# A change to a kernel

A Trainium2 kernel in raw Bass. Each change is traced through the code before it is run; then its result is given, and at the end why.

## The inputs

From the reference program:

~~~python
kernel_name = 'mk_gnn_resnorm_d4_gnn_r8_3b2ffe'
~~~

The reference program's inputs, by name, type and shape:

~~~text
x: float32 [6250, 256]
src: int32 [100000]
dst: int32 [100000]
edge_type_16: int32 [100000]
edge_type_8: int32 [100000]
L0_gnn_w1: float32 [256, 256]
L0_gnn_b1: float32 [256]
L0_gnn_g1: float32 [256]
L0_gnn_beta1: float32 [256]
L0_gnn_wr: float32 [256, 256]
L0_gnn_br: float32 [256]
L0_gnn_wroot: float32 [256, 256]
L0_gnn_w2: float32 [256, 256]
L0_gnn_b2: float32 [256]
L0_gnn_g2: float32 [256]
L0_gnn_beta2: float32 [256]
L1_gnn_W_rel: float32 [3, 8, 256, 256]
L1_gnn_W_root: float32 [3, 256, 256]
L1_gnn_bias: float32 [3, 256]
L2_gnn_relvectors: float32 [16, 256]
L2_gnn_w_ih: float32 [768, 256]
L2_gnn_w_hh: float32 [768, 256]
L2_gnn_b_ih: float32 [768]
L2_gnn_b_hh: float32 [768]
L3_gnn_W: float32 [256, 256]
L3_gnn_att_src: float32 [4, 64]
L3_gnn_att_dst: float32 [4, 64]
L3_gnn_bias: float32 [256]
L3_gnn_ln_gamma: float32 [256]
L3_gnn_ln_beta: float32 [256]
~~~

## The kernel

This version passes the check below. Parts that the changes do not touch are left out, as marked.

~~~python
from contextlib import ExitStack
import concourse.bass as bass
from concourse import mybir
F32 = mybir.dt.float32
BF16 = mybir.dt.bfloat16
F16 = mybir.dt.float16
I32 = mybir.dt.int32
ALU = mybir.AluOpType
ACT = mybir.ActivationFunctionType
AX = mybir.AxisListType.X
P = 128
N, D, E = 6250, 256, 100000
NT = -(-N // P)
# ... lines 14 to 17 left out
SB = 16
# ... lines 19 to 27 left out
U = 16
HALF = U // 2
MAXCH = (E + NT * (P - 1)) // P
CI = -(-MAXCH // U)
NCH = CI * U
R1, L1 = 8, 3
R2 = 16
RB = R2 + 2
H, F = 4, 64
# ... lines 37 to 41 left out
BIG = float(2 ** 100)
BANKS = 4
SLOTS = 8
OHS = 8
AHEAD = 6
GR = 8
# ... lines 48 to 56 stand in the diff
READY0 = 4
assert 0 < ETAIL <= 32 and EC % NG >= max(POOL_G) and EC // NG == TB - 1
assert NT == TU * TI and NCH == U * CI and U == 2 * GR and NCH % GR == 0
assert all(U * min(t + READY, CI) * NT >= (t + 1) * NCH for t in range(NT)) and CI - READY <= NT
# ... lines 61 to 64 left out
PREP_DVE = {n: k + 1 for k, n in enumerate([
    "base", "src", "w1s", "cvec", "bound", "marks", "bucket", "planes", "diag0", "y_front", "y_back"])}
class Link:
    def __init__(self, eng, sem):
        self.eng, self.sem, self.base, self.n = eng, sem, 0, 0
# ... lines 70 to 78 left out
def program(nc, a, out):
    ctx = ExitStack()
    with ctx:
        def sb(name, shape, dt=F32):
            return ctx.enter_context(nc.sbuf_tensor(name, shape, dt))
        def sem(name):
            return ctx.enter_context(nc.semaphore(name))
        def dram(name, shape, dt=F32):
            return nc.dram_tensor(name, shape, dt, kind="Internal").ap()
        slots_d = dram("slots_d", [P * NCH, 4])
# ... lines 89 to 94 stand in the diff
        A = AY[:, 0:NT * WA].rearrange("p (t d) -> p t d", d=WA)
        Y = AY[:, NT * WA:NT * (WA + D)]
        Y3 = Y[:, :].rearrange("p (t d) -> p t d", d=D)
        edges = sb("edges", [P, 4, NCH], I32)
        edges_f = edges[:, :, :].bitcast(F32)
        g = sb("g", [P, U, D + R2])
        gflat = g[:, :, :].rearrange("p u d -> p (u d)")
        bucket_of = sb("bucket_of", [1, NCH], I32)
        order_of = sb("order_of", [1, NT], I32)
        wt = sb("wt", [P, 4, KD, D])
        rows0 = sb("rows0", [P, 7, D])
# ... lines 106 to 112 stand in the diff
        small = sb("small", [P, 64])
        ps = ctx.enter_context(nc.psum_tensor("ps", [P, 8, 512], F32))
# ... lines 115 to 135 left out
        eflat = edges[:, :, :].rearrange("p w c -> p (w c)").bitcast(F16)
# ... lines 137 to 165 left out
        prow = small[:, 61:62]
# ... lines 167 to 196 left out
        rflat = rows0[:, :, :].rearrange("p k d -> p (k d)")
        gates, hn, inn = rflat[:, 2 * D:4 * D], rflat[:, 4 * D:5 * D], rflat[:, 5 * D:6 * D]
# ... lines 199 to 201 left out
        o3 = KD * D
        att_st = Y[:, o3:o3 + 2 * D].rearrange("p (s d) -> p s d", s=2)
        o3 += 2 * D
        bias3, gamma3, beta3 = (Y[:, o3 + k * D:o3 + (k + 1) * D] for k in range(3))
        o3 += 3 * D
        node_l = Y[:, o3:o3 + NT * 3 * H].rearrange("p (t h) -> p t h", h=3 * H)
# ... lines 208 to 213 stand in the diff
            Y[:, o3 + k * NT * H:o3 + (k + 1) * NT * H].rearrange("p (t h) -> p t h", h=H) for k in range(2))
        o3 += 2 * NT * H
# ... lines 216 to 227 stand in the diff
        parts = Y[:, o3:o3 + kr].bitcast(BF16).rearrange("p (s n) -> p s n", s=2)
        o3 += kr
        pick = Y[0:kr, o3:o3 + GR * H // 2].bitcast(BF16)
        o3 += GR * H // 2
        pick_f = Y[0:kr, o3:o3 + GR * H]
        o3 += GR * H
        lg = Y[:, o3:o3 + GR * 2 * H].rearrange("p (s h) -> p s h", s=GR)
        o3 += GR * 2 * H
        lower = Y[:, o3:o3 + GR * H].rearrange("p (s h) -> p s h", s=GR)
        o3 += GR * H
        red = Y[:, o3:o3 + 4 * H].rearrange("p (s h) -> p s h", s=4)
        o3 += 4 * H
        old_m, fm, f_e, f_x = (Y[:, o3 + 2 * H * k:o3 + 2 * H * (k + 1)] for k in range(4))
        o3 += 8 * H
        assert o3 <= NT * D
# ... lines 243 to 246 left out
        def group_at(k):
            b = k % GBUF
# ... lines 249 to 257 left out
        oflat = oh[:, :, :].rearrange("p s n -> p (s n)")
        spare = [v.bitcast(F16)[:, 0:6 * P].rearrange("p (s k n) -> p s k n", s=2, k=3) for v in (
            oflat, turned[:, :, :].rearrange("p s d -> p (s d)"), rflat[:, 0:2 * D])]
        def lhs(r, k):
            return spare[r // 2][:, r % 2, k, :]
        product_t = oflat.rearrange("p (k d) -> p k d", k=KD)
        b2_row, mu_row, cov, nmu_row = rows0[:, 2, :], rows0[:, 3, :], rows0[:, 4:6, :], rows0[0:1, 6, :]
        br_row = stage[0:1, 1, :]
        w_agg, w_self, w_out = wt[:, 0], wt[:, 1], wt[:, 3]
        shift_rows, cturned0 = wt[0:R17, 2, 0, :], wt[0:R17, 2, 1, 0:P]
        active, active_t, y_tile, y_sq = (rows0[:, k, :] for k in range(3, 7))
        affine = rflat[:, 3 * D:5 * D]
        diagonals = turned[:, :, :].rearrange("p s d -> p (s d)").rearrange("p (k n) -> p k n", k=4)
        stats0 = rflat[:, 5 * D:5 * D + 12].rearrange("p (t s) -> p t s", s=6)
        mv0 = rflat[:, 5 * D + 12:5 * D + 16].rearrange("p (t s) -> p t s", s=2)
# ... lines 273 to 277 left out
        s_ident = sem("s_ident")
# ... lines 279 to 282 left out
        s_w0 = sem("s_w0")
        s_vec0 = sem("s_vec0")
# ... lines 285 to 291 stand in the diff
        s_ohc = sem("s_ohc")
        s_ohp = sem("s_ohp")
# ... lines 294 to 309 left out
        s_x1 = sem("s_x1")
        s_stage = {k: sem(f"s_stage{k}") for k in range(2, NPH)}
# ... lines 312 to 318 stand in the diff
        s_x = sem("s_x")
        s_g = [sem(f"s_g{k}") for k in range(U)]
        s_oh = sem("s_oh")
        s_mm = sem("s_mm")
        s_add = sem("s_add")
        s_wrel = [sem(f"s_wrel{k}") for k in range(L1)]
# ... lines 325 to 329 left out
        s_quarter = sem("s_quarter")
        s_quarter_out = [sem(f"s_quarter_out{k}") for k in range(4)]
# ... lines 332 to 342 left out
        s_att_row = sem("s_att_row")
        s_att_out = sem("s_att_out")
        s_coef = sem("s_coef")
        s_own_in = [sem(f"s_own_in{n}") for n in range(3)]
        s_share = sem("s_share")
# ... lines 348 to 361 stand in the diff
        s_maxed = sem("s_maxed")
        s_dm = sem("s_dm")
# ... lines 364 to 369 left out
        s_mm3 = sem("s_mm3")
# ... lines 371 to 374 left out
        mat0 = ["L0_gnn_w1", "L0_gnn_wr", "L0_gnn_wroot", "L0_gnn_w2"]
        vec0 = [(g1c, "L0_gnn_g1"), (beta1c, "L0_gnn_beta1"), (b1c, "L0_gnn_b1"), (g2c, "L0_gnn_g2"), (beta2c, "L0_gnn_beta2")]
# ... lines 377 to 382 stand in the diff
            return ps[:, j % SLOTS // 2, j % 2 * D:(j % 2 + 1) * D]
        def all_rows(v):
            return v.rearrange("(o d) -> o d", o=1).broadcast_to([P, v.shape[0]])
        def over_tiles(v):
            return v.rearrange("p (o d) -> p o d", o=1).broadcast_to([P, NT, D])
        def tile_at(v, t, width=D):
            return v[:, bass.ds(t, 1), 0:width].rearrange("p o d -> p (o d)")
# ... lines 390 to 396 left out
        def buckets_of(engine, i):
            _, values = nc.values_load_multi_w_load_instructions(
                bucket_of[0:1, bass.ds(U * i, U)], engines=(engine,), min_val=0, max_val=NT - 1,
                skip_runtime_bounds_check_because="a bucket's number counts which of NT - 1 ends lie before a chunk")
            return values
        def bucket_by_size(engine, t):
            _, values = nc.values_load_multi_w_load_instructions(
                order_of[0:1, bass.ds(t, 1)], engines=(engine,), min_val=0, max_val=NT - 1,
                skip_runtime_bounds_check_because="the buckets' numbers in another order")
            return values[0]
        def beside_sweep(eng, trip, dense, ready=READY):
# ... lines 408 to 410 left out
            for i in range(ready + 1, CI):
                trip(i, i - ready, i - ready - 1)
            for v in range(CI - ready, NT + 1):
# ... lines 414 to 438 left out
        def _(sp):
            for k, v in enumerate(edge_in):
                sp.dma_start(edges[:, k, 0:EC], v[0:P * EC].rearrange("(p e) -> p e", e=EC)).then_inc(s_edge_in, 16)
# ... lines 442 to 446 left out
            sp.dma_start(slots_d.rearrange("(p q c) w -> p q (c w)", p=P, q=4),
                         blank.rearrange("p (o c) -> p o c", o=1).broadcast_to([P, 4, NCH])).then_inc(s_blank_d, 16)
            for k, n in enumerate(mat0):
                sp.dma_start(nat0[:, k], a[n].rearrange("(b p) d -> p b d", p=P)).then_inc(s_w0, 16)
            sp.dma_start(b2_row, all_rows(a["L0_gnn_b2"])).then_inc(s_vec0, 16)
# ... lines 452 to 471 left out
            sp.dma_start(bias1, a["L1_gnn_bias"].rearrange("(o l) d -> o l d", o=1).broadcast_to([P, L1, D]))\
                .then_inc(s_rel_out[1], 16)
            def store_rel(i, b, t):
                sp.wait_ge(s_rel_dve, 1 + 2 * (t + 1))
                sp.wait_ge(s_rel_act, 1 + 2 * (t + 1))
                sp.dma_start(rel_d[0].rearrange("(r n) d -> n r d", r=R1)[bass.ds(t * P, P), :, :],
# ... lines 478 to 483 left out
            load_wrel(1)
# ... lines 485 to 490 stand in the diff
                sp.dma_start(nat2[:, k], a[n].rearrange("(b p) d -> p b d", p=P)).then_inc(s_w2, 16)
# ... lines 492 to 494 left out
            sp.dma_start(b_hn, all_rows(a["L2_gnn_b_hh"][2 * D:G3])).then_inc(s_w2, 16)
# ... lines 496 to 498 left out
            for k, n in enumerate(["L3_gnn_att_src", "L3_gnn_att_dst"]):
                sp.dma_start(att_st[:, k, :], all_rows(a[n].rearrange("h f -> (h f)"))).then_inc(s_w3, 16)
            for v, n in ((bias3, "L3_gnn_bias"), (gamma3, "L3_gnn_ln_gamma"), (beta3, "L3_gnn_ln_beta")):
                sp.dma_start(v, all_rows(a[n])).then_inc(s_w3, 16)
            for u in range(NT):
                bucket = bucket_by_size(mybir.EngineType.SP, u)
# ... lines 505 to 510 stand in the diff
                sp.dma_start(own[b], batch(rows, b)[:, :, 0:D]).then_inc(s_own_in[own_part(b)], 16)
# ... lines 512 to 518 left out
        def _(pool):
            pool.memset(edges[:, 0, EC:EP], NT * P).then_inc(s_edge_pad, 1)
            pool.memset(edges[:, 1:4, EC:EP], 0).then_inc(s_edge_pad, 1)
            pool.iota(col[:, :], pattern=[[1, P]], base=0, channel_multiplier=0,
                      allow_small_or_imprecise_dtypes=True).then_inc(s_const, 1)
            pool.iota(prow, pattern=[[1, 1]], base=0, channel_multiplier=1,
# ... lines 525 to 527 left out
            pool.memset(ones[:, :], 1.0).then_inc(s_const, 1)
# ... lines 529 to 535 left out
            for t in range(TB):
                if t % 2 == 0:
                    pool.wait_ge(s_slots, t // 2 + 1)
                for k in range(POOL_G[t % 2]):
# ... lines 540 to 543 left out
                    pool.indirect_dma_start(
                        out=slots_d, out_offset=bass.IndirectOffsetOnAxis(ap=slot_row[:, at:at + 1], axis=0),
                        in_=payload[:, at, :], in_offset=None).then_inc(s_sc[k], 16)
# ... lines 547 to 551 left out
            def gathers(word, table, width, free, ahead):
                for c in range(NCH):
                    j = c % U
                    pool.wait_ge(free, ahead + c + 1)
                    pool.indirect_dma_start(
                        out=g[:, j, 0:width], out_offset=None, in_=table,
                        in_offset=bass.IndirectOffsetOnAxis(ap=edges[:, word, c:c + 1], axis=0)).then_inc(s_g[j], 16)
# ... lines 559 to 563 left out
            for layer in range(1, L1):
                for q in range(4):
                    pool.wait_ge(s_quarter_out[q], 16 * (1 + NT * layer))
# ... lines 567 to 570 left out
            for c in range(NCH):
                k, j = c // GR, c % GR
                if k >= GBUF:
# ... lines 574 to 580 stand in the diff
                return act.activation(o, v, ACT.Copy)
            act.sem_inc(s_lhs, ROUTES)
            act.sem_inc(s_gelu, 1)
            act.sem_inc(s_gturned, 1)
            act.sem_inc(s_quarter, 2)
# ... lines 586 to 588 left out
            for s in s_quarter_out:
                act.sem_inc(s, 16)
            for k in range(4):
                act.wait_ge(s_turn_w, k + 1)
                copy(wt[:, k].rearrange("p k (b o) -> p k b o", b=KD),
                     ps[:, k, :].rearrange("p (b k o) -> p k b o", b=KD, k=KD)).then_inc(s_wt, 1)
            act.wait_ge(s_prep_pe, PREP_PE["csum"])
            act.activation(mu_row, ps[:, 5, 0:D], ACT.Copy, scale=1.0 / N).then_inc(s_prep_act, 1)
            act.activation(nmu_row, ps[0:1, 5, 0:D], ACT.Copy, scale=-1.0).then_inc(s_prep_act, 1)
            for i in range(0, NSB):
                for q in range(per_sb):
# ... lines 600 to 603 left out
                    for k in range(3):
                        ins = act.activation(lhs(r, k), ohp[:, r, :], ACT.Copy,
                                             scale=payload[:, bass.ds(SB * i + at, 1), k])
                    ins.then_inc(s_lhs, 1)
            act.wait_ge(s_prep_pe, PREP_PE["gram"])
            act.activation(cov.rearrange("p k d -> p (k d)"), ps[:, 7, :], ACT.Copy, scale=1.0 / N).then_inc(s_prep_act, 1)
# ... lines 610 to 624 left out
            copy(shift_rows, ps[0:R17, 4, 0:D]).then_inc(s_prep_act, 1)
            def conv_tile(v):
# ... lines 627 to 630 left out
                copy(stage[:, 1, :], tile_at(X, bucket)).then_inc(s_stage[2], 1)
# ... lines 632 to 634 left out
                copy(cturned0, ps[0:R17, 7, 0:P]).then_inc(s_turned[2], 1)
# ... lines 636 to 640 left out
                copy(active_t, ps[:, 7, P:P + D]).then_inc(s_gturned, 1)
                act.wait_ge(s_evac[2], 1 + v + 1)
# ... lines 643 to 653 left out
            copy(affine, ps[:, 4, :]).then_inc(s_prep_act, 1)
# ... lines 655 to 665 left out
            def rel_stage(t, b):
                act.wait_ge(s_x1, t + 1)
                copy(stage[:, b, :], tile_at(X, t)).then_inc(s_stage[3], 1)
            def rel_step(i, b, t):
# ... lines 670 to 674 left out
                copy(turned[:, b, :], ps[:, 6 + b, 0:D]).then_inc(s_turned[3], 1)
# ... lines 676 to 686 left out
            for layer in range(1, L1):
                table = rel_d[layer % 2].rearrange("(r n) d -> n r d", r=R1)
                def rel_tile(v):
# ... lines 690 to 692 left out
                    act.activation(stage[:, 0, :], tile_at(A, bucket), ACT.Relu).then_inc(s_stage[ph], 1)
                    act.wait_ge(s_turn[ph], 1 + v + 1)
                    act.wait_ge(s_prod[ph], 1 + v)
                    copy(turned[:, 0, :], ps[:, 7, 0:D]).then_inc(s_turned[ph], 1)
                    for q in range(4):
                        act.wait_ge(s_quarter_mm, first + q + 1)
                        act.wait_ge(s_quarter_out[q], 16 * (1 + NT * (layer - 1) + v))
                        copy(quarter[:, q, :], ps[:, 4 + q % 2, :]).then_inc(s_quarter, 1)
                        act.wait_ge(s_quarter, 2 + first + q + 1)
                        act.dma_start(table[bass.ds(bucket * P, P), 2 * q:2 * q + 2, :],
                                      quarter[:, q, :].rearrange("p (r d) -> p r d", r=2)).then_inc(s_quarter_out[q], 16)
                for i in range(READY, CI):
                    act.wait_ge(s_add, U + NCH * layer + U * i)
                    rel_tile(i - READY)
# ... lines 707 to 712 stand in the diff
                    act.wait_ge(s_turn_w2, KD * k + h + 1)
                    copy(wt2[:, k, h, 0:512], ps[:, 2 * h, :])
                    copy(wt2[:, k, h, 512:G3], ps[:, 2 * h + 1, 0:G3 - 512]).then_inc(s_gru_w, 1)
            act.wait_ge(s_turn_w2, 2 * KD + 1)
            copy(relvec_t, ps[:, 4, 0:KD * R2].rearrange("p (k r) -> p k r", k=KD)).then_inc(s_gru_w, 1)
            act.wait_ge(s_turn_w2, 2 * KD + 2)
            copy(rel_gates[0:R2, 0:512], ps[0:R2, 5, :])
            copy(rel_gates[0:R2, 512:G3], ps[0:R2, 6, 0:G3 - 512]).then_inc(s_gru_w, 1)
            def gru_tile(v, t, u):
                if u is not None:
# ... lines 723 to 725 left out
                    copy(stage[:, 1, :], tile_at(X, last)).then_inc(s_stage[7], 1)
# ... lines 727 to 729 left out
                if u is not None:
                    act.wait_ge(s_turn[7], 1 + u + 1)
                    act.wait_ge(s_prod[7], 1 + u)
                    copy(turned[:, 1, :], ps[:, 7, 0:D]).then_inc(s_turned[7], 1)
                if v is not None:
                    bucket = bucket_by_size(mybir.EngineType.Activation, v)
                    act.wait_ge(s_turn[6], 1 + v)
                    copy(stage[:, 0, :], tile_at(A, bucket))
                    copy(cstage[:, 0:R2], A[:, bass.ds(bucket, 1), D:D + R2].rearrange("p o r -> p (o r)"))
                    copy(stage2, tile_at(X, bucket)).then_inc(s_stage[6], 1)
# ... lines 740 to 742 left out
                if v is not None:
                    act.wait_ge(s_turn[6], 1 + v + 1)
                    act.wait_ge(s_prod[6], 1 + v)
                    copy(turned[:, 0, :], ps[:, 6, 0:D])
                    copy(turned2, ps[:, 6, D:2 * D])
                    copy(cturned, ps[0:RB, 7, 0:P]).then_inc(s_turned[6], 1)
# ... lines 749 to 755 left out
            for i in range(READY + 2, CI):
                act.wait_ge(s_add, U + NCH * 4 + U * i)
                gru_tile(i - READY, i - READY - 1, i - READY - 2)
            act.wait_ge(s_add, U + NCH * 5)
# ... lines 760 to 779 stand in the diff
                act.wait_ge(s_lt, k + 1)
                copy(spread_t[:, k % 2, :], ps[0:kr, 7, 0:P]).then_inc(s_ltc, 1)
            def weigh(c):
                row = group_at(c // GR)[:, c % GR, :]
                act.wait_ge(s_ex, c // GR + 1)
                for h in range(H):
                    ins = act.activation(row[:, h * F:(h + 1) * F], row[:, h * F:(h + 1) * F], ACT.Copy,
                                         scale=row[:, D + h:D + h + 1])
# ... lines 788 to 816 stand in the diff
                act.wait_ge(s_mv, (1 if b == 0 else 2 * b) if n == 0 else (2 * b + 3 if b < TI - 1 else 2 * TI))
                for i in range(TU):
                    t = TU * b + i
                    ins = act.activation(o[:, i, :], v(i), ACT.Identity, bias=mv_2[n][:, t, 0:1], scale=mv_2[n][:, t, 1:2])
                return ins
            def shared(b):
                for t in range(TU * b, TU * (b + 1)):
                    for h in range(H):
                        ins = act.activation(A[:, t, h * F:(h + 1) * F], A[:, t, h * F:(h + 1) * F], ACT.Copy,
                                             scale=t_l[:, t, h:h + 1])
# ... lines 827 to 839 left out
        def _(pe):
# ... lines 841 to 845 left out
            pe.wait_ge(s_ident, 1)
# ... lines 847 to 857 left out
            def sum_chunk(order, width, i, j):
                c = NCH * order + U * i + j
                pe.wait_ge(s_oh, c + 1)
                pe.wait_ge(s_g[j], 16 * (CI * order + i + 1))
# ... lines 862 to 871 left out
            def marks(t):
                return mine[:, :, NG * t:NG * (t + 1)]
# ... lines 874 to 897 left out
            def route(n):
# ... lines 899 to 901 left out
                for k in range(3):
                    pe.matmul(ps[:, 2 * k, :], lhs(r, k), ohc[:, r, 0:512], start=False, stop=last,
                              skip_group_check=True)
# ... lines 905 to 945 left out
            pe.transpose(ps[0:NT, 0, P:2 * P], end_b, ident[:, :]).then_inc(s_prep_pe, 1)
            pe.wait_ge(s_prep_dve, PREP_DVE["marks"])
# ... lines 948 to 954 left out
            def conv_steps(j, v):
                if v is None:
                    return
                if j == 2:
# ... lines 959 to 963 left out
                    pe.transpose(ps[0:R17, 7, 0:P], cst, ident[:, :]).then_inc(s_turn[2], 1)
# ... lines 965 to 980 left out
                if j == 10:
                    pe.wait_ge(s_gturned, 1 + v + 1)
                    pe.wait_ge(s_evac[2], 1 + v)
# ... lines 984 to 987 left out
                if j == U - 1:
                    pe.wait_ge(s_evac[2], 1 + v + 1)
# ... lines 990 to 1014 left out
            def rel_products(t, b):
# ... lines 1016 to 1025 left out
                pe.wait_ge(s_evac[3], 1 + t)
# ... lines 1027 to 1037 left out
            pe.wait_ge(s_evac[3], 1 + NT)
            for layer in range(1, L1):
                w, ph = relations[layer % 2], 3 + layer
                def rel_turn(t):
                    pe.wait_ge(s_stage[ph], t + 1)
                    pe.wait_ge(s_turned[ph], 1 + t)
                    for k in range(KD):
                        ins = pe.transpose(ps[:, 7, k * P:(k + 1) * P], stage[:, 0, k * P:(k + 1) * P], ident[:, :])
                    ins.then_inc(s_turn[ph], 1)
                def rel_quarter(t, q):
                    if q == 0:
                        pe.wait_ge(s_turned[ph], 1 + t + 1)
                    pe.wait_ge(s_quarter, 4 * (NT * (layer - 1) + t) + q + 1)
# ... lines 1051 to 1054 left out
                def rel_root(t):
                    pe.wait_ge(s_evac[ph], 1 + t)
# ... lines 1057 to 1069 left out
                    for j in range(U):
                        steps(j, v, t)
# ... lines 1072 to 1079 stand in the diff
                    if w:
                        pe.wait_ge(s_gru_w, k + 1)
                    for b in range(nb2):
                        ins = pe.transpose(ps[:, 2 * k + b // 4, b % 4 * P:(b % 4 + 1) * P],
                                           nat2[:, w, b, k * P:(k + 1) * P], ident[:, :])
                    ins.then_inc(s_turn_w2, 1)
            for k in range(KD):
                ins = pe.transpose(ps[:, 4, k * R2:(k + 1) * R2], relvec[:, k * P:(k + 1) * P], ident[0:R2, 0:R2])
# ... lines 1088 to 1095 left out
            def gru_steps(j, v, t, u):
# ... lines 1097 to 1118 left out
                if v is not None and j == 12:
                    pe.wait_ge(s_stage[6], v + 1)
                    pe.wait_ge(s_turned[6], 1 + v)
                    if u is not None:
                        pe.wait_ge(s_evac[7], 1 + u + 1)
                    for w, at in ((stage[:, 0, :], 0), (stage2, D)):
                        for k in range(KD):
                            pe.transpose(ps[:, 6, at + k * P:at + (k + 1) * P], w[:, k * P:(k + 1) * P], ident[:, :])
                    pe.transpose(ps[0:RB, 7, 0:P], cstage, ident[:, :]).then_inc(s_turn[6], 1)
# ... lines 1128 to 1140 left out
            pe.wait_ge(s_evac[7], 1 + NT)
            marks_b = ident[:, :].bitcast(BF16).rearrange("p (n two) -> p n two", two=2)[:, :, 1]
            def logit_rows(k):
                pe.wait_ge(s_parts, k + 1)
                if k:
                    pe.wait_ge(s_ltc, k)
# ... lines 1147 to 1174 stand in the diff
                for j in range(GR):
                    ins = pe.matmul(ps[:, 6, 2 * H * j:2 * H * (j + 1)], ohT[:, j, :],
                                    node_l[:, bass.ds(buckets[j], 1), H:3 * H].rearrange("p o h -> p (o h)"),
# ... lines 1178 to 1183 stand in the diff
                pe.matmul(ps[:, 2 + c % 2, 0:W3], ohb[:, c % OHR, :], group_at(c // GR)[:, c % GR, 0:W3],
                          start=True, stop=True).then_inc(s_mm3, 1)
            pe.wait_ge(s_acc0, 1)
            logit_rows(0)
            for i in range(NGR + 2):
                k = i - 1
                for j in range(GR):
                    c = GR * i + j
                    if j == 0 and 0 <= k < NGR:
# ... lines 1193 to 1195 left out
                    if j == 1 and 0 <= k < NGR:
                        own_logits(k, buckets)
                    if j == 6 and i + 1 < NGR:
# ... lines 1199 to 1202 left out
        def _(dve):
            link = Link(dve, s_dve)
            dve.sem_inc(s_add, U)
            dve.sem_inc(s_cand, 1)
            for s in [*s_evac.values(), s_rel_dve]:
# ... lines 1208 to 1216 stand in the diff
            dve.memset(mix[:, 0:4 * R17], 0.0)
            dve.memset(cst, 1.0)
            dve.memset(minus_one, -1.0)
            dve.memset(zero_col, 0.0)
            dve.tensor_scalar(unit1, col[0:1, 0:R17], float(R2), None, ALU.is_equal)
            dve.tensor_scalar(tail_mask, prow, float(ETAIL), None, ALU.is_lt)
            link(dve.tensor_scalar(pmask, prow, float(LAST), None, ALU.is_lt))
            dve.memset(nmask[:, 0:NT - 1], 1.0)
            link(dve.tensor_copy(nmask[:, NT - 1:NT], pmask))
            dst_i, src_i, rel_i, typ_i = (edges[:, k, 0:EP] for k in range(4))
# ... lines 1227 to 1229 left out
            for b in range(NT):
                dve.tensor_scalar(mine[:, b, :], bucket_h, float(b), None, ALU.is_equal).then_inc(s_mine, 1)
# ... lines 1232 to 1276 left out
            def slots_of(at):
# ... lines 1278 to 1285 left out
                dve.scalar_tensor_tensor(slot_row[:, bass.ds(at, SB)], slot_p[:, bass.ds(at, SB)], float(NCH),
                                         slot_c[:, bass.ds(at, SB)], ALU.mult, ALU.add).then_inc(s_slots, 1)
            def slot_marks(i, q):
# ... lines 1289 to 1292 left out
                dve.tensor_scalar(ohp[:, r, :], col_h, slot_p[:, bass.ds(at, 1)], None, ALU.is_equal).then_inc(s_ohp, 1)
# ... lines 1294 to 1372 left out
            link(dve.tensor_tensor(pairs, by_other(rank_b), by_bucket(iota_b), ALU.is_equal))
            link(dve.tensor_tensor(pairs, pairs, by_other(iota_b), ALU.mult))
            link(dve.tensor_reduce(order_f, pairs, AX, ALU.add))
            link(dve.tensor_copy(order_of[0:1, :], order_f[0:1, :]))
            dve.wait_ge(s_zero, 2)
            def layer_norm(v):
# ... lines 1379 to 1392 left out
                for i in range(0, TI):
                    for j in range(TU):
                        t = TU * i + j
                        ins = dve.tensor_scalar(tile_at(v, t), tile_at(v, t), mv[:, bass.ds(t, 1), 0],
                                                mv[:, bass.ds(t, 1), 1], ALU.subtract, ALU.mult)
                    link(ins)
            ahead_buckets = {}
            def sums_trip(order, i, beside=None):
                width = D if order else WA
# ... lines 1402 to 1407 stand in the diff
                        .then_inc(s_oh, 1)
# ... lines 1409 to 1413 left out
                for j in range(U):
                    if U * i + j + AHEAD < NCH:
                        one_hot(U * i + j + AHEAD)
                    if j == HALF and i + 1 < CI:
                        ahead_buckets[(i + 1) % 2] = buckets_of(mybir.EngineType.DVE, i + 1)
                    c = NCH * order + U * i + j
                    t = buckets[j]
                    if not order or j % 2 == 0:
                        dve.wait_ge(s_mm, U + c + (2 if order else 1))
                    dve.tensor_tensor(tile_at(A, t, width), tile_at(A, t, width), sum_slot(order, j), ALU.add)\
# ... lines 1424 to 1426 left out
            def sums(order):
                for i in range(0, CI):
                    sums_trip(order, i)
                dve.wait_ge(s_add, U + NCH * (order + 1))
            def take_conv(j, v):
                if v is not None and j == 12:
# ... lines 1433 to 1435 left out
                    dve.tensor_tensor(y_tile, ps[:, 4, D:2 * D], b2_row, ALU.add).then_inc(s_evac[2], 1)
# ... lines 1437 to 1482 left out
            def take_rel(t, i, b):
# ... lines 1484 to 1490 left out
                dve.tensor_tensor(tile_at(A, t), ps[:, 4, 0:D], bias1[:, 0, :], ALU.add).then_inc(s_evac[3], 1)
# ... lines 1492 to 1523 left out
            dve.wait_ge(s_evac[3], 1 + NT)
            for layer in range(1, L1):
                def take_root(t):
                    bucket = bucket_by_size(mybir.EngineType.DVE, t)
                    dve.wait_ge(s_prod[3 + layer], 1 + t + 1)
                    dve.tensor_tensor(tile_at(A, bucket), ps[:, 6, 0:D], bias1[:, layer, :], ALU.add)\
                        .then_inc(s_evac[3 + layer], 1)
# ... lines 1531 to 1533 left out
                dve.wait_ge(s_evac[3 + layer], 1 + NT)
# ... lines 1535 to 1542 left out
            def gru_steps(j, t, u, bt, bu):
                if t is not None or u is not None:
                    link.ended()
                if u is not None:
# ... lines 1547 to 1559 left out
                    if j == 10:
                        dve.sem_inc(s_evac[7], 1)
# ... lines 1562 to 1576 left out
                    if j == 15:
                        dve.tensor_scalar(part[2], rest[:, 1, :], 1.0, None, ALU.mult).then_inc(s_att_row, 1)
# ... lines 1579 to 1617 left out
            dve.wait_ge(s_att_row, NT)
            id4 = ident[0:kr, 0:kr].rearrange("r (j s h) -> r j s h", j=GR, s=PARTS)
            pick4 = [v.rearrange("r (j h) -> r j h", j=GR) for v in (pick_f, pick)]
            link(dve.tensor_tensor(pick4[0], id4[:, :, 0, :], id4[:, :, 1, :], ALU.add))
            link(dve.tensor_tensor(pick4[1], pick4[0], id4[:, :, 2, :], ALU.add))
            link(dve.tensor_copy(max_l, src_l))
# ... lines 1624 to 1637 stand in the diff
                if c:
                    dve.wait_ge(s_maxed, c)
                dve.tensor_tensor(tile_at(max_l, t, H), tile_at(max_l, t, H), red[:, c % 4, :], ALU.max).then_inc(s_maxed, 1)
            def added(c, t):
                dve.wait_ge(s_mm3, c + 1)
# ... lines 1643 to 1666 left out
            def rescaled(k, t):
# ... lines 1668 to 1671 left out
                f4 = f_x[:, 0:H].rearrange("p (h o) -> p h o", o=1).broadcast_to([P, H, F])
                link.begin(dve.tensor_tensor(a_t.rearrange("p (h f) -> p h f", f=F), a_t.rearrange("p (h f) -> p h f", f=F), f4,
                                             ALU.mult))
                a_d = A[:, bass.ds(t, 1), D:W3].rearrange("p o h -> p (o h)")
                link.begin(dve.tensor_tensor(a_d, a_d, f_x[:, 0:H], ALU.mult))
# ... lines 1677 to 1692 stand in the diff
                            tiles[i + 1] = group_buckets(mybir.EngineType.DVE, i + 1)
                    late = c - GR - ADD_LAG
                    if 0 <= late < NCH:
                        added(late, tiles[late // GR][late % GR])
                    if j == 1 and 0 <= k < NGR:
                        lowered(k, tiles[k][0], tiles[i][0] if i < NGR else None)
                    if i < NGR:
                        for m in (0, 1) if j == 1 else (j,) if j > 1 else ():
                            maxed(GR * i + m, tiles[i][m])
                    if j == ADD_LAG - 1 and 0 <= k < NGR:
# ... lines 1703 to 1710 left out
            dve.wait_ge(s_fx, NGR + 1)
# ... lines 1712 to 1778 left out
~~~

## The check

Each version is built for the chip and then run in the instruction-level simulator with its race detector on. The run must end, and the outputs must be finite and agree with the reference within bounds. A version can fail by a data race, a semaphore race, a deadlock, NaN or inf, wrong values, a read of memory that it has not written, or a refusal by the build. The simulator fills memory that was never written with NaN and refuses most reads of bytes that still belong to an earlier tile.

## Change 1, to the kernel above

~~~diff
--- before.py
+++ after.py
@@ -48,9 +48,9 @@
 NGR = NCH // GR
 GBUF = 4
 OHR = 3 * GR
-MISSES = 8
+BLOCKS = -(-NCH // P)
+SP_BANKS = (0, 1, 4, 5)
 PARTS = 3
-OH_LEAD, MISS_LEAD = 3, 2
 EX_AT, SC_LAG, MM_LAG, ADD_LAG = 3, 4, 6, 7
 NPH = 8
 READY = 4
@@ -89,6 +89,8 @@
         rows_d = dram("rows_d", [NP, D])
         rel_d = [dram(f"rel_d{k}", [R1 * NP, D]) for k in range(2)]
         att_d = dram("att_d", [NP, W4])
+        marks_d = dram("marks_d", [NGR, P, GR * P])
+        lanes_d = dram("lanes_d", [NCH, P])
         X = sb("X", [P, NT, D])
         WA = D + R2
         AY = sb("AY", [P, NT * WA + NT * D])
@@ -106,7 +108,7 @@
         col = sb("col", [P, P])
         ident = sb("ident", [P, P])
         ones = sb("ones", [P, P])
-        big_ident = sb("big_ident", [P, H, P], BF16)
+        big_ident = sb("big_ident", [P, P], BF16)
         stage = sb("stage", [P, 2, D])
         turned = sb("turned", [P, 2, D])
         oh = sb("oh", [P, OHS // 2, P])
@@ -208,6 +210,8 @@
         o3 += NT * 3 * H
         src_l, dst_l, max_l = (node_l[:, :, k * H:(k + 1) * H] for k in range(3))
         assert o3 <= 2 * nb2 * D
+        lanes = wt[:, :, :, :].rearrange("p (b w) k d -> p b (w k d)", b=2)
+        lane_rows = wt[:, 0:2, :, :].rearrange("p w k d -> p (w k d)")
         att_tmp = wt[:, 3].rearrange("p k d -> p (k d)")
         rest = wt[:, 2, 0, 0:2 * H].rearrange("p (k h) -> p k h", k=2)
         t_l, ex_l = (
@@ -216,12 +220,11 @@
         scratch3 = o3
         ohb = Y[:, o3:o3 + OHR * P].rearrange("p (s n) -> p s n", s=OHR)
         o3 += OHR * P
-        ohT = Y[:, o3:o3 + GR * P].rearrange("p (s e) -> p s e", s=GR)
-        o3 += GR * P
+        ohT = rflat[:, 0:GR * P].rearrange("p (s e) -> p s e", s=GR)
         g_more = Y[:, o3:o3 + (GBUF - 2) * GR * W4].rearrange("p (s d) -> p s d", d=W4)
         o3 += (GBUF - 2) * GR * W4
-        miss = Y[:, o3:o3 + MISSES * P // 2].bitcast(BF16).rearrange("p (s n) -> p s n", s=MISSES)
-        o3 += MISSES * P // 2
+        miss = Y[:, o3:o3 + GR * P].bitcast(BF16).rearrange("p (s n) -> p s n", s=2)
+        o3 += GR * P
         kr = GR * PARTS * H
         spread_t = Y[0:kr, o3:o3 + P].bitcast(BF16).rearrange("p (s e) -> p s e", s=2)
         o3 += P
@@ -285,7 +288,6 @@
         s_turn_w = sem("s_turn_w")
         s_wt = sem("s_wt")
         s_mine = sem("s_mine")
-        s_slot_col = sem("s_slot_col")
         s_rank = sem("s_rank")
         s_read = sem("s_read")
         s_slots = sem("s_slots")
@@ -312,7 +314,7 @@
         s_turn = {k: sem(f"s_turn{k}") for k in range(2, NPH)}
         s_turned = {k: sem(f"s_turned{k}") for k in range(2, NPH)}
         s_prod = {k: sem(f"s_prod{k}") for k in range(2, NPH)}
-        s_evac = {k: sem(f"s_evac{k}") for k in range(2, NPH)}
+        s_evac = {k: sem(f"s_evac{k}") for k in range(2, NPH) if k != 6}
         s_table = sem("s_table")
         s_var = sem("s_var")
         s_root = sem("s_root")
@@ -348,14 +350,17 @@
         s_mv = sem("s_mv")
         s_hat = sem("s_hat")
         s_done = sem("s_done")
-        s_gg = [sem(f"s_gg{k}") for k in range(GBUF)]
         s_acc0 = sem("s_acc0")
         s_parts = sem("s_parts")
         s_lt = sem("s_lt")
         s_ltc = sem("s_ltc")
-        s_ohb = sem("s_ohb")
+        s_lane_turn = sem("s_lane_turn")
+        s_lane_row = sem("s_lane_row")
+        s_lane_out = sem("s_lane_out")
+        s_lane_in = [sem(f"s_lane_in{k}") for k in range(2)]
+        s_marks_moved = [sem(f"s_marks_moved{k}") for k in range(OHR // GR)]
+        marks_out = (16 * (NCH // 8), 16 * (NCH // 8), 0)
         s_oht = sem("s_oht")
-        s_ohts = sem("s_ohts")
         s_miss = sem("s_miss")
         s_spread = sem("s_spread")
         s_red = sem("s_red")
@@ -377,6 +382,8 @@
         A2 = A[:, :, 0:D]
         def one_hot_at(k):
             return oh[:, k, :] if k < OHS // 2 else rows0[:, (k - OHS // 2) // 2, (k % 2) * P:(k % 2 + 1) * P]
+        def ring_half(h):
+            return rflat[:, 0:4 * P] if h else oflat
         def sum_slot(order, j):
             if not order:
                 return ps[:, j % BANKS, 0:WA]
@@ -485,6 +492,10 @@
             sp.wait_ge(s_prep_dve, PREP_DVE["planes"])
             sp.wait_ge(s_prod[3], 2 + NT)
             load_wrel(2)
+            for n in range(NCH // 4):
+                sp.wait_ge(s_oh, NCH * L1 + 4 * (n + 1))
+                sp.dma_start(marks_d[n // 2, :, 4 * P * (n % 2):4 * P * (n % 2 + 1)], ring_half(n % 2))\
+                    .then_inc(s_marks_moved[n % 2], 16)
             sp.wait_ge(s_x, 2)
             sp.dma_start(node_rows(rows_d), X[:, :, :]).then_inc(s_table, 16)
             for k, n in enumerate(["L2_gnn_w_ih", "L2_gnn_w_hh"]):
@@ -505,6 +516,27 @@
                 sp.wait_ge(s_att_row, u + 1)
                 sp.dma_start(att_d[bass.ds(bucket * P, P), :], A[:, bass.ds(bucket, 1), 0:W4].rearrange("p o d -> p (o d)"))\
                     .then_inc(s_att_out, 16)
+            def lanes_in(k):
+                if k > 1:
+                    sp.wait_ge(s_miss, k - 1)
+                sp.dma_start(lanes[:, k % 2, :], all_rows(lanes_d[GR * k:GR * (k + 1), :].rearrange("c e -> (c e)")))\
+                    .then_inc(s_lane_in[k % 2], 16)
+            def marks_in(k):
+                n = OHR // GR
+                if k >= n:
+                    sp.wait_ge(s_mm3, GR * (k - n + 1))
+                sp.dma_start(ohb[:, GR * (k % n):GR * (k % n + 1), :].rearrange("p s n -> p (s n)"), marks_d[k])\
+                    .then_inc(s_marks_moved[k % n], 16)
+            sp.wait_ge(s_lane_out, 16 * (2 if NCH % P else 1))
+            for b in range(2):
+                sp.wait_ge(s_marks_moved[b], 16 * (NCH // 8))
+            sp.wait_ge(s_att_row, NT)
+            lanes_in(0)
+            lanes_in(1)
+            for k in range(NGR):
+                marks_in(k)
+                if k + 2 < NGR:
+                    lanes_in(k + 2)
             sp.wait_ge(s_add3, NCH)
             rows = node_rows(att_d)
             for b in range(TI):
@@ -574,7 +606,7 @@
                     pool.wait_ge(s_mm3, GR * (k - GBUF) + j + 1)
                 pool.indirect_dma_start(
                     out=group_at(k)[:, j, 0:W4], out_offset=None, in_=att_d,
-                    in_offset=bass.IndirectOffsetOnAxis(ap=edges[:, 0, c:c + 1], axis=0)).then_inc(s_gg[k % GBUF], 16)
+                    in_offset=bass.IndirectOffsetOnAxis(ap=edges[:, 0, c:c + 1], axis=0)).then_inc(s_g[k % GBUF], 16)
         @block.scalar
         def _(act):
             def copy(o, v):
@@ -707,6 +739,17 @@
                 act.wait_ge(s_add, U + NCH * (layer + 1))
                 for v in range(CI - READY, NT):
                     rel_tile(v)
+            act.wait_ge(s_lane_turn, 1)
+            for q in range(4):
+                act.wait_ge(s_quarter_out[q], 16 * (1 + NT * (L1 - 1)))
+            copy(lane_rows[:, 0:4 * P], ps[:, 4, :])
+            copy(lane_rows[:, 4 * P:BLOCKS * P], ps[:, 5, 0:(BLOCKS - 4) * P]).then_inc(s_lane_row, 1)
+            act.wait_ge(s_lane_row, 1)
+            whole = NCH // P
+            act.dma_start(lanes_d[0:whole * P, :].rearrange("(b c) e -> c b e", c=P),
+                          lane_rows[:, 0:whole * P].rearrange("c (b e) -> c b e", e=P)).then_inc(s_lane_out, 16)
+            if NCH % P:
+                act.dma_start(lanes_d[whole * P:NCH, :], lane_rows[0:NCH % P, whole * P:BLOCKS * P]).then_inc(s_lane_out, 16)
             root(mv[:, :, 1])
             for k in range(2):
                 for h in range(KD):
@@ -760,20 +803,19 @@
             for v in range(CI - READY, NT + 2):
                 gru_tile(v if v < NT else None, v - 1 if v < NT + 1 else None, v - 2)
             act.wait_ge(s_att_row, NT)
-            def misses(c):
-                if c >= MISSES:
-                    act.wait_ge(s_spread, c - MISSES + 1)
-                act.activation(miss[:, c % MISSES, :], col[:, :], ACT.Abs, bias=edges_f[:, 2, c:c + 1], scale=-1.0)\
-                    .then_inc(s_miss, 1)
-            def turned_marks(k, half):
-                act.wait_ge(s_oht, 2 * k + half + 1)
+            def misses(k):
+                act.wait_ge(s_lane_in[k % 2], 16 * (k // 2 + 1))
+                if k > 1:
+                    act.wait_ge(s_spread, GR * (k - 1))
+                act.activation(miss[:, k % 2, :], lanes[:, k % 2, :], ACT.Abs, bias=prow, scale=-1.0).then_inc(s_miss, 1)
+            def turned_marks(k):
+                act.wait_ge(s_miss, k + 1)
                 if k:
                     act.wait_ge(s_dm, k)
-                n = GR // 2
-                copy(ohT[:, n * half:n * (half + 1), :].rearrange("p s e -> p (s e)"), ps[:, 4 + half, :])\
-                    .then_inc(s_ohts, 1)
+                act.activation(ohT[:, :, :].rearrange("p s e -> p (s e)"), miss[:, k % 2, :], ACT.Relu, bias=ones[:, 0:1],
+                               scale=-1.0).then_inc(s_oht, 1)
             def logit_parts(k):
-                act.wait_ge(s_gg[k % GBUF], 16 * GR * (k // GBUF + 1))
+                act.wait_ge(s_g[k % GBUF], 16 * (CI * 5 + GR * (k // GBUF + 1)))
                 copy(parts[:, k % 2, :].rearrange("p (s n) -> p s n", s=GR), group_at(k)[:, :, W3:W4].bitcast(BF16))\
                     .then_inc(s_parts, 1)
             def logit_rows(k):
@@ -788,29 +830,26 @@
                 ins.then_inc(s_wr_act, 1)
             logit_parts(0)
             logit_rows(0)
-            for c in range(MISS_LEAD):
-                misses(c)
+            misses(0)
             for i in range(NGR + 2):
                 k = i - 1
                 for j in range(GR):
                     c = GR * i + j
-                    if c + MISS_LEAD < NCH:
-                        misses(c + MISS_LEAD)
+                    if j == 1 and i + 1 < NGR:
+                        misses(i + 1)
                     if j == EX_AT and 0 <= k < NGR:
                         act.wait_ge(s_e, k + 1)
                         act.activation(group_at(k)[:, :, D:W3], lower, ACT.Exp).then_inc(s_ex, 1)
                         act.wait_ge(s_f, k + 1)
                         act.activation(f_x[:, 0:H], f_e[:, 0:H], ACT.Exp).then_inc(s_fx, 1)
                     if j == 5 and i < NGR:
-                        turned_marks(i, 0)
+                        turned_marks(i)
                     if 0 <= c - GR - SC_LAG < NCH:
                         weigh(c - GR - SC_LAG)
                     if j == 5 and i + 1 < NGR:
                         logit_parts(i + 1)
                     if j == GR - 1 and i + 1 < NGR:
                         logit_rows(i + 1)
-                if i < NGR:
-                    turned_marks(i, 1)
             act.wait_ge(s_f, NGR + 1)
             act.activation(ex_l, t_l, ACT.Exp).then_inc(s_fx, 1)
             def applied(n, b, o, v):
@@ -1072,8 +1111,13 @@
                 pe.wait_ge(s_wrel[layer], 32)
                 beside_sweep(pe, trip, dense)
                 pe.wait_ge(s_evac[ph], 1 + NT)
+            for b in range(BLOCKS):
+                n = min(P, NCH - P * b)
+                ins = pe.transpose(ps[0:n, 4 + b // 4, b % 4 * P:(b % 4 + 1) * P], edges_f[:, 2, P * b:P * b + n], ident[:, :])
+            ins.then_inc(s_lane_turn, 1)
             sums(L1, D)
             pe.wait_ge(s_add, U + NCH * (1 + L1))
+            pe.wait_ge(s_lane_row, 1)
             pe.wait_ge(s_w2, 96)
             for w in range(2):
                 for k in range(KD):
@@ -1147,28 +1191,23 @@
                 pe.matmul(ps[0:kr, 7, 0:P], parts[:, k % 2, :], marks_b, start=True, stop=True).then_inc(s_lt, 1)
             def spread(c):
                 k, j = c // GR, c % GR
-                half, n = j // (GR // 2), GR // 2
-                pe.wait_ge(s_ohb, c + 1)
-                if k and j % n == 0:
-                    pe.wait_ge(s_ohts, 2 * (k - 1) + half + 1)
-                ins = pe.transpose(ps[:, 4 + half, j % n * P:(j % n + 1) * P], ohb[:, c % OHR, :], ident[:, :])
-                if j % n == n - 1:
-                    ins.then_inc(s_oht, 1)
                 if j == 0:
+                    pe.wait_ge(s_miss, k + 1)
                     pe.wait_ge(s_ltc, k + 1)
-                pe.wait_ge(s_miss, c + 1)
-                if c > 1:
-                    pe.wait_ge(s_red, c - 1)
-                o = ps[:, c % 2, :]
-                pe.matmul(o, miss[:, c % MISSES, :], big_ident[:, :, :].rearrange("p h e -> p (h e)"), start=True, stop=False,
-                          skip_group_check=True)
+                n = len(SP_BANKS)
+                if c >= n:
+                    pe.wait_ge(s_red, c - n + 1)
+                o = ps[:, SP_BANKS[c % n], :]
+                pe.matmul(o.rearrange("p (h e) -> p h e", h=H), big_ident[:, :],
+                          miss[:, k % 2, P * j:P * (j + 1)].rearrange("p (o e) -> p o e", o=1).broadcast_to([P, H, P]),
+                          start=True, stop=False, skip_group_check=True)
                 for h in range(H):
                     at = H * j + h
                     ins = pe.matmul(o[:, h * P:(h + 1) * P], pick[:, at:at + 1].broadcast_to([kr, P]), spread_t[:, k % 2, :],
                                     start=False, stop=(h == H - 1), skip_group_check=True)
                 ins.then_inc(s_spread, 1)
             def own_logits(k, buckets):
-                pe.wait_ge(s_ohts, 2 * (k + 1))
+                pe.wait_ge(s_oht, k + 1)
                 pe.wait_ge(s_maxed, GR * (k + 1))
                 if k:
                     pe.wait_ge(s_l0, k)
@@ -1178,6 +1217,9 @@
                                     start=True, stop=True)
                 ins.then_inc(s_dm, 1)
             def weighed(c):
+                k, n = c // GR, OHR // GR
+                if c % GR == 0:
+                    pe.wait_ge(s_marks_moved[k % n], marks_out[k % n] + 16 * (k // n + 1))
                 pe.wait_ge(s_wr_act, c + 1)
                 if c > 1:
                     pe.wait_ge(s_add3, c - 1)
@@ -1208,9 +1250,7 @@
                 dve.sem_inc(s, 1)
             dve.wait_ge(s_const, 2)
             link(dve.tensor_scalar(ident[:, :], col[:, :], prow, None, ALU.is_equal))
-            for h in range(H):
-                ins = dve.tensor_scalar(big_ident[:, h, :], ident[:, :], -BIG, None, ALU.mult)
-            ins.then_inc(s_ident, 1)
+            dve.tensor_scalar(big_ident[:, :], ident[:, :], -BIG, None, ALU.mult).then_inc(s_ident, 1)
             dve.tensor_scalar(tri, col[:, :], prow, None, ALU.is_gt)
             dve.tensor_scalar(trest, col[:, :], prow, None, ALU.is_le)
             dve.tensor_copy(col_h, col[:, :])
@@ -1402,6 +1442,8 @@
                 def one_hot(k):
                     c, j = NCH * order + k, k % U
                     dve.wait_ge(s_mm, U + c - OHS + 1)
+                    if k % 4 == 0 and (order == L1 and k >= OHS or order == L1 + 1 and k < OHS):
+                        dve.wait_ge(s_marks_moved[k // 4 % 2], 16 * (k // 8 if order == L1 else NCH // 8))
                     if not order:
                         dve.tensor_scalar(g[:, j, D:WA], col[:, 0:R2], edges_f[:, 3, k:k + 1], None, ALU.is_equal)
                     dve.tensor_scalar(one_hot_at(j % OHS), col[:, :], edges_f[:, 2, k:k + 1], None, ALU.is_equal)\
@@ -1624,14 +1666,9 @@
             dve.wait_ge(s_att_out, 16 * NT)
             link(dve.memset(A[:, :, 0:W3], 0.0))
             dve.sem_inc(s_acc0, 1)
-            def marks(c):
-                if c >= OHR:
-                    dve.wait_ge(s_mm3, c - OHR + 1)
-                dve.tensor_scalar(ohb[:, c % OHR, :], col[:, :], edges_f[:, 2, c:c + 1], None, ALU.is_equal)\
-                    .then_inc(s_ohb, 1)
             def reduced(c):
                 dve.wait_ge(s_spread, c + 1)
-                dve.tensor_reduce(red[:, c % 4, :], ps[:, c % 2, :].rearrange("p (h e) -> p h e", h=H), AX, ALU.max)\
+                dve.tensor_reduce(red[:, c % 4, :], ps[:, SP_BANKS[c % len(SP_BANKS)], :].rearrange("p (h e) -> p h e", h=H), AX, ALU.max)\
                     .then_inc(s_red, 1)
             def maxed(c, t):
                 dve.wait_ge(s_red, c + 1)
@@ -1677,16 +1714,12 @@
                 link.ended()
             tiles = {0: group_buckets(mybir.EngineType.DVE, 0)}
             link(dve.tensor_copy(old_m[:, 0:H], tile_at(max_l, tiles[0][0], H)))
-            for c in range(OH_LEAD):
-                marks(c)
             for i in range(NGR + 2):
                 k = i - 1
                 for j in range(GR):
                     c = GR * i + j
                     if c < NCH:
                         reduced(c)
-                    if c + OH_LEAD < NCH:
-                        marks(c + OH_LEAD)
                     if j == 0:
                         tiles = {n: v for n, v in tiles.items() if n >= i - 2}
                         if i + 1 < NGR:
~~~

### Trace

1. Diff in order.
   - Constants: NT=49, CI=52, NCH=832, NGR=104, BLOCKS=7; SP_BANKS=(0,1,4,5).
   - New DRAM `marks_d`, `lanes_d`; `big_ident` shrinks to [P,P].
   - `lanes` and `lane_rows` alias `wt`; `ohT` moves to `rflat[:,0:1024]`; `miss` becomes two slots of 1024 bf16.
   - Semaphores: `s_slot_col`, `s_evac[6]`, four `s_gg`, `s_ohb`, `s_ohts` go (8). `s_lane_turn`, `s_lane_row`, `s_lane_out`, two `s_lane_in`, three `s_marks_moved` come (8).
   - SP: 208 ring stores in order 3, then `lanes_in` and `marks_in`.
   - Pool: group gathers count on `s_g`.
   - ACT: lane rows out of PSUM banks 4 and 5; `misses` and `turned_marks` per group.
   - PE: 7 transposes into banks 4 and 5 before `sums(L1, D)`; new `spread`; waits in `weighed`.
   - DVE: ring waits in `one_hot`; `marks` removed; `reduced` reads the new banks.

2. Ring stores. Slots 0–3 are `oflat`; slots 4–7 are rows0 rows 0 and 1, which is `rflat[:,0:512]`, so `ring_half` matches. Store n waits `s_oh` ≥ 832·3+4(n+1). At order 3, k=8 waits `s_marks_moved[0]` ≥ 16 (store 0) and k=12 waits [1] ≥ 16 (store 1). k=824 waits [0] ≥ 16·103, stores 0,2,…,204, whose last is the preceding use of that half. Order 4, k=0 and k=4 wait 16·104, the whole total. Overwrite of a half still being stored is closed by the added `dve.wait_ge`. Only one store per half is in flight, so the DMA count cannot mix.

3. Is SP stuck in that loop while order 3 needs it? The instructions behind it begin with `sp.wait_ge(s_x, 2)`, and PE needs `s_w2` only after `sums(L1, D)` and `s_add`. The printed lines give no cycle; where `s_x` rises is left out.

4. Marks back in. `marks_in(k)` lands in ohb slots 8(k%3).., waiting `s_mm3` ≥ 8(k-2), so group k-3 is consumed. `weighed` waits `marks_out[k%3] + 16(k//3+1)`: k=0 gives 1680, k=2 gives 16, k=103 (slot 1) gives 1664+16·35. SP has already waited 1664 on semaphores 0 and 1. The counts agree.

5. `s_g` reuse. Orders 0 to 4 leave each `s_g[j]` at 16·52·5. Group k adds 8 DMAs on `s_g[k%4]`, and ACT waits 16(260+8(k//4+1)). Group k+4 gathers only after group k's `s_mm3`, so the batches do not overlap. The last value is 16·468.

6. Lanes. Is the shape right? `lanes[:,b,:]` is 2·2·256=1024 = GR·P. `lanes_in(k)` waits `s_miss` ≥ k-1, the reader of the same slot. `misses(k)` waits `s_spread` ≥ 8(k-1), so group k-2 has left the slot. ACT's own `turned_marks(k-2)` precedes it on the queue and its completion is carried through `s_oht`, `own_logits` and `s_dm`. `wt` also holds `att_tmp` and `rest`; SP waits `s_att_row` ≥ NT, and `s_lane_out` ≥ 32 covers the earlier reads of `lane_rows`.

7. Spread values. Output row i, edge e gets -BIG·|i - lane_e|, since the stationary operand is -BIG times the identity. The old form had miss as the stationary operand and gives the same. Integers up to 127 are exact in bf16. `Relu(1 - miss)` is the transposed one-hot in fp32. The moving operand is H·P=512 columns, one bank. `spread(c)` waits `s_red` ≥ c-3, so `reduced(c-4)` has left that bank. `weighed` uses banks 2 and 3, `own_logits` 6, logit rows 7: no bank is shared.

8. Group-loop deadlock? ACT at i, j=1 needs `lanes_in(i+1)`, issued in SP trip i-1, behind `s_mm3` ≥ 8(i-3), long met with a lag of 14 chunks. `turned_marks(i)` waits `s_dm` ≥ i, as the old half did. `own_logits(k)` waits `s_oht` ≥ k+1, met in trip k. No cycle is printed.

9. Lane transposes. Blocks 0–3 fill bank 4; blocks 4–6 fill bank 5 columns 0:384, block 6 having 64 rows. ACT reads all 128 rows of it; the other 64 hold earlier quarter results, so they were written, and only `lane_rows[0:64,...]` is stored. `pe.wait_ge(s_lane_row, 1)` protects bank 4 from the later `relvec` transpose. Order 3's sums use banks 0–3. The exit is closed; the entrance needs its own step.

10. What frees banks 4 and 5 before the first new transpose? ACT drains quarters from them: `copy(quarter[:, q, :], ps[:, 4 + q % 2, :]).then_inc(s_quarter, 1)`. PE writes quarter m after `s_quarter` ≥ m+1; with the seed of 2, this proves copies 0..m-2 done. Over two layers there are 392 quarters. Before the last, m=391, PE waits 392, so copies 0..389 are done. Copies 390 (bank 4) and 391 (bank 5) are not covered.

11. Does the next PE wait cover them? `pe.wait_ge(s_evac[ph], 1 + NT)` is raised by `take_root`, which waits `s_prod` from PE and reads bank 6 on DVE. That chain is PE to DVE to PE and never passes ACT's quarter copies. ACT's last `rel_tile(48)` also stops between quarters on `s_quarter_out[q]`, a DMA completion of the previous tile, and issues a DMA after each copy, so it can trail. The added `act.wait_ge(s_lane_turn, 1)` orders ACT after the transposes, the wrong direction for this hazard. Does `s_quarter_out` help? It is waited by ACT only, after the transposes.

12. Was there an old user needing the same guard? PE's next write to these banks was `ps[:, 4, ...]` for `relvec`, after order 3 and `s_w2`. The early transposes are new there. The Trainium skill's PSUM page says a TensorE write against a ScalarE read in one bank and quadrant is a collision, not arbitrated. PE's lines 1057 to 1069, which place the quarters and root, are left out; the printed waits do not cover the last two copies.

13. Other places. ohT over gates and ring half 1 is guarded by ACT's `act.wait_ge(s_att_row, NT)`. Y scratch falls by 512 words, so space is no concern. Left-out uses of the removed semaphores cannot be seen.

14. Ranking. Ring, lanes, marks and arithmetic hold. The remaining fault is the unguarded entry of the lane transposes into banks 4 and 5 while ACT may still be reading the last two quarters of layer 2. The forecast is a data race in PSUM at that point, less than certain because the lines placing the final dense steps are hidden.

Verdict before the run: it fails with a data race (chance of passing: 36 in 100).

### Result

The version failed with a data race.

~~~text
PsumBankConflict: PSUM bank conflict (core 0): PE WRITE(ps) and the earlier Activation READ(ps) both use PSUM bank 4, partitions 0-31, and nothing orders them: the earlier instruction is Activation instruction #2853 and engine PE is only synchronized with Activation instructions through #2851.
Prior Instruction I-33605 : ACT Activation wait:S[s_quarter_out2]>=1568 out=[dt.float32@wt_set+1024:[[2048, 128], [1, 512]]] in=[dt.float32@ps_set+2048:[[4096, 128], [1, 512]], 0, 1, 0] func=ActivationFunctionType.Copy  update:S[s_quarter]++1
Current Instruction I-59726 :  PE Matmult wait:S[s_evac5]>=50 out=[dt.float32@ps_set+2048:[[4096, 128], [1, 128]]] in=[dt.float32@ident_set:[[128, 128], [1, 128]], dt.float32@edges_set+1664:[[3328, 128], [1, 128]]] start_tensor_calc=True stop_tensor_calc=True is_transpose=True tile_size=(128, 128) tile_position=(0, 0) 
~~~

## Trying a fix

Steps 10 and 11 found it: the ACT read of `ps_set+2048`, bank 4, waiting `s_quarter_out2` >= 1568 = 16*(1+49+48), is copy 390. PE's transpose has only `s_evac5` >= 50. A repair must count copies 390 and 391: `s_quarter` reaches 2+392 = 394 after both.

~~~diff
--- before.py
+++ after.py
@@ -1112,4 +1112,5 @@
                 beside_sweep(pe, trip, dense)
                 pe.wait_ge(s_evac[ph], 1 + NT)
+            pe.wait_ge(s_quarter, 2 + 4 * NT * (L1 - 1))
             for b in range(BLOCKS):
                 n = min(P, NCH - P * b)
~~~

The wait needs all 394 counts, so both last copies have left banks 4 and 5 before the first transpose. ACT makes those copies ahead of its own wait on `s_lane_turn`, and they need only earlier PE products and stores, so no cycle arises. The seed of 2 and 392 copies match the printed waits. The risk is a second fault in the lane, ring or group stages that this conflict hid, partly behind left-out lines. Chance of passing: 79 in 100.

The patched version passed the check.

The run confirms that waiting for the 394 counts closes the conflict and causes no deadlock; the patched version was not run on a chip. It cures the fault for banks 4 and 5 and holds the transposes, with the PE work behind them, until the last two quarter copies are done. The forecast's "they need only earlier PE products and stores" is false: ACT also waits on DVE's `s_add`, in `act.wait_ge(s_add, U + NCH * (layer + 1))`.

## Why change 1 failed

The deciding rule is in the message and in the Trainium skill's PSUM page: two engines may not use one bank and quadrant unordered. Before the change, PE's next printed write to bank 4 was the `relvec` transpose, behind order 3's sums. Ahead of it stands `pe.wait_ge(s_gru_w, k + 1)`, and ACT raises `s_gru_w` only with copies that follow its quarter copies, so that write was ordered.

On a chip. That page says the chip does not arbitrate, so a run with overlap would raise an error and damage the copy; such a run is not run here.

The trace in hindsight. The forecast before the run was right, and steps 10 and 11 decided it. The message names the copy in bank 4; the one in bank 5 is the same gap, not named.

Step 11 is false in "It is waited by ACT only, after the transposes": Pool has `pool.wait_ge(s_quarter_out[q], 16 * (1 + NT * layer))`, and ACT also waits on it before every quarter copy. Step 6 is false in "its completion is carried through `s_oht`, `own_logits` and `s_dm`": `misses(k)` runs in trip k-1 at j=1, when ACT has waited only `s_dm` ≥ k-2, covering `own_logits(k-3)`.

Steps 3, 12 and 13 rested partly on left-out lines. The patched version's pass reports no other fault in them.

To carry over. When PE work is moved earlier into PSUM banks that ACT drains, order it after the last drains, by a count of the drain semaphore that includes its seed or by another wait that is ordered behind them. A double-buffered wait with a seed of two leaves the last two copies uncovered, and a wait on another engine's evacuation of another bank covers them only if that evacuation is itself ordered after them.
